# A change to a kernel

A Trainium2 kernel in raw Bass. Each change is traced through the code before it is run; then its result is given, and at the end why.

## The inputs

The reference program's inputs, by name, type and shape:

~~~text
x: float32 [6250, 32]
src: int32 [200000]
dst: int32 [200000]
edge_attr_3: float32 [200000, 3]
edge_attr_32: float32 [200000, 32]
L0_gnn_W: float32 [512, 32]
L0_gnn_b: float32 [32]
L1_gnn_w: float32 [4, 32, 32]
L1_gnn_fc_w: float32 [1, 64]
L1_gnn_fc_b: float32 [1]
L1_gnn_bias: float32 [32]
L2_gnn_W1a: float32 [32, 128]
L2_gnn_b1a: float32 [128]
L2_gnn_W2a: float32 [128, 32]
L2_gnn_b2a: float32 [32]
L2_gnn_W1b: float32 [32, 128]
L2_gnn_b1b: float32 [128]
L2_gnn_W2b: float32 [128, 32]
L2_gnn_b2b: float32 [32]
L3_gnn_lin0_w: float32 [32, 32]
L3_gnn_lin0_b: float32 [32]
L3_gnn_en1_w: float32 [128, 32]
L3_gnn_en1_b: float32 [128]
L3_gnn_en2_w: float32 [1024, 128]
L3_gnn_en2_b: float32 [1024]
L3_gnn_conv_bias: float32 [32]
L3_gnn_gru_wih: float32 [96, 32]
L3_gnn_gru_whh: float32 [96, 32]
L3_gnn_gru_bih: float32 [96]
L3_gnn_gru_bhh: float32 [96]
~~~

## The kernel

This version passes the check below. Parts that the changes do not touch are left out, as marked.

~~~python
import concourse.bass as bass
from concourse import mybir
from contextlib import ExitStack
F32 = mybir.dt.float32
I32 = mybir.dt.int32
I16 = mybir.dt.int16
ALU = mybir.AluOpType
ACT = mybir.ActivationFunctionType
AXX = mybir.AxisListType.X
P = 128
D = 32
ROW = 40
# ... lines 13 to 15 left out
EH = 128
STEPS = 6
U = 4
Q = 4
# ... lines 20 to 25 stand in the diff
RING = 8
class Kit:
    pass
class Steps:
    def __init__(self, engine, sem, base=0):
        self.engine, self.sem, self.base, self.n = engine, sem, base, 0
# ... lines 32 to 39 left out
def shapes(n_nodes, n_edges):
# ... lines 41 to 58 left out
    group = P // NEAR
# ... lines 60 to 65 left out
def each_turn(engine, first, end, turn, join=JOIN):
    whole = (end - first) // join
# ... lines 68 to 71 left out
    for i in range(first + whole * join, end):
# ... lines 73 to 87 left out
        last = k.nc.tensor.matmul(flat[:, b * 512:(b + 1) * 512], k.zeros[:, 0:P], k.zeros[:, :],
                                  start=True, stop=True)
    last.then_inc(done, 1)
def layernorm_relu(k, step, x, h, big, small, squares_summed, scaled):
    v = k.nc.vector
    wide = [P, k.NB, D]
    step(v.tensor_reduce(small[:, 0, :], x[:, :, :], AXX, ALU.add))
# ... lines 95 to 97 left out
    step(v.tensor_reduce(small[:, 1, :], big[:, :, :], AXX, ALU.add))
# ... lines 99 to 106 left out
def load_and_prepare(k, a):
    nc = k.nc
    with ExitStack() as ctx:
        sb = lambda n, s, d=F32: ctx.enter_context(nc.sbuf_tensor(n, s, d))
        sem = semaphores(k, ctx)
# ... lines 112 to 125 left out
        pad_made, turned, steps = sem("pad_made"), sem("turned"), sem("prep_steps")
# ... lines 127 to 130 left out
        def _(sp):
# ... lines 132 to 155 left out
            for j in range(NEAR):
                load(k.en2_b[j * D:(j + 1) * D, :], a["L3_gnn_en2_b"].rearrange("(i o) -> i o", o=D))
# ... lines 158 to 171 left out
        def _(pool):
# ... lines 173 to 179 left out
            step(nc.gpsimd.memset(k.ident[:, :], 0.0))
            step(nc.gpsimd.memset(k.ones[:, :], 1.0))
            step(nc.gpsimd.affine_select(out=k.ident[:, :], in_=k.ident[:, :], compare_op=ALU.not_equal,
# ... lines 183 to 186 left out
        def _(pe):
# ... lines 188 to 190 left out
            for c in range(8):
                flip(tp[:, c // 4, c % 4 * P:c % 4 * P + P], en2_rows[:, c, :], k.ident[:, :])
            flip(tp[0:D, 2, 0:EH], en1_rows[:, :], k.ident[:, :])
            for s in range(2):
                flip(tp[0:D, 2, P + s * 96:P + s * 96 + 96], gru_rows[:, s, :], k.ident[0:96, 0:96])
            flip(tp[0:D, 3, 0:D], lin_rows[:, :], k.ident[0:D, 0:D]).then_inc(turned, 1)
        @block.vector
        def _(dve):
# ... lines 199 to 204 left out
            for s in range(2):
                step(v.tensor_tensor(w1_fc[:, :, :], w1_rows[:, :, :],
                                     fc[:, s * D:s * D + D].unsqueeze(1).to_broadcast([D, HEADS, D]), ALU.mult))
                step(v.tensor_reduce(k.wa[:, s * HEADS:(s + 1) * HEADS], w1_fc[:, :, :], AXX, ALU.add))
            step(v.tensor_tensor(k.gate_b[:, 0:2 * D], gru_b[:, 0, 0:2 * D], gru_b[:, 1, 0:2 * D], ALU.add))
            step(v.tensor_copy(k.gate_b[:, 2 * D:4 * D].rearrange("p (s f) -> p s f", s=2), gru_b[:, :, 2 * D:3 * D]))
            layernorm_relu(k, step, k.X, k.H, big, small, squares_summed, scaled)
            dve.wait_ge(turned, 1)
            for c in range(8):
# ... lines 214 to 219 stand in the diff
            step(v.tensor_copy(k.lin[:, :], tp[0:D, 3, 0:D]))
def place_tiles(k, sb, nc, ctx, s):
    T1 = k.TC + 1
    part = sb("part", [P, T1], I32)
# ... lines 224 to 227 left out
    tiles, last, start = sb("tiles", [P, k.NB]), sb("last", [P, k.NB]), sb("start", [P, k.NB])
# ... lines 229 to 231 left out
    mask = sb("mask", [P, T1]) if s else ctx.enter_context(nc.psum_tensor(f"mask{s}", [P, 2048], F32))
    sums = ctx.enter_context(nc.psum_tensor(f"count_sums{s}", [P, 512], F32))
    return part, rank, low, scanned, count, tiles_i, tiles, last, start, tile_no, ended, of_tile, of_tile_i, mask, sums
def place_key(k, dve, step, s, tiles, counted, summed, numbered, table):
    v = k.nc.vector
    T1 = k.TC + 1
    part, rank, low, scanned, count, tiles_i, tile, last, start, tile_no, ended, of_tile, of_tile_i, mask, sums = tiles
# ... lines 239 to 244 left out
    dve.wait_ge(summed, 1)
# ... lines 246 to 266 left out
    step(v.tensor_reduce(of_tile[:, :], ended[:, :, :], AXX, ALU.add))
# ... lines 268 to 270 left out
    step(v.tensor_copy(part[:, :], rank[:, :]))
    step(v.tensor_scalar(k.keys[:, :], part[:, :], P - 1, None, ALU.bitwise_and))
    step(v.tensor_scalar(part[:, :], part[:, :], 7, None, ALU.logical_shift_right))
    step(v.tensor_copy(low[:, :], k.keys[:, :]))
    step(v.tensor_copy(rank[:, :], part[:, :]))
    step(v.scalar_tensor_tensor(low[:, :], low[:, :], float(k.NT), rank[:, :], ALU.mult, ALU.add))
    step(v.tensor_copy(k.place[s][:, :], low[:, :]))
def store_blocks(k, sp, s, of_tile_i, table, tabled):
    nc = k.nc
    sp.wait_ge(table, 1)
    with nc.allow_non_contiguous_dma(reason="a small table is turned"):
# ... lines 282 to 285 left out
def count_up(k, pe, count, sums, counted, summed):
    pe.wait_ge(counted, 1)
    k.nc.tensor.matmul(sums[:, 0:k.NB], k.ones[:, :], count[:, :], start=True, stop=True)
    k.nc.tensor.matmul(sums[:, P:P + k.NB], k.below[:, :], count[:, :], start=True, stop=True).then_inc(summed, 1)
# ... lines 290 to 292 left out
def place_edges(k, a):
    nc, s = k.nc, 1
    T1 = k.TC + 1
    with ExitStack() as ctx:
        sb = lambda n, sh, d=F32: ctx.enter_context(nc.sbuf_tensor(f"p1_{n}", sh, d))
        sem = semaphores(k, ctx, "p1_")
        keys = sb("keys", [P, 2, T1], I32)
        tiles = place_tiles(k, sb, nc, ctx, s)
        part, count, tile_no, of_tile_i, sums = tiles[0], tiles[4], tiles[9], tiles[12], tiles[14]
        loaded, cleared, counted, summed = sem("keys_in"), sem("keys_cleared"), sem("counted"), sem("summed")
# ... lines 303 to 315 left out
        def _(pe):
            count_up(k, pe, count, sums, counted, summed)
        @block.vector
        def _(dve):
# ... lines 320 to 324 left out
            for h in (1, 0):
                step(v.tensor_scalar(part[:, :], keys[:, h, :], 7, None, ALU.logical_shift_right))
                step(v.tensor_copy(k.hi[:, h, :], part[:, :]))
                step(v.tensor_copy(k.words[:, :, h], keys[:, h, :]))
                step(v.tensor_scalar(part[:, :], keys[:, h, :], P - 1, None, ALU.bitwise_and))
                step(v.tensor_copy(k.words[:, :, 2 + h], part[:, :]))
            place_key(k, dve, step, s, tiles, counted, summed, numbered, table)
def refine_tiles(k, ctx):
# ... lines 333 to 339 left out
    f.PIECES = 4
    f.PIECE = NT // f.PIECES
    assert f.PIECE * f.PIECES == NT and f.PIECE * TAIL == 2 * NT
    sb = lambda n, sh, d=F32: ctx.enter_context(nc.sbuf_tensor(f"f_{n}", sh, d))
# ... lines 344 to 353 left out
    f.part, f.blk_i = sb("part", [P, NT], I32), sb("blk_i", [P, k.BC * P], I32)
    f.blk_of_i, f.blk_of = sb("blk_of_i", [P, k.BC], I32), sb("blk_of", [P, k.BC])
    f.in_block, f.number, f.before = sb("in_block", [P, k.BC, NB]), sb("number", [P, 1]), sb("before", [P, P])
# ... lines 357 to 362 left out
    f.nodes = sb("nodes", [P, k.IC, NEAR])
    f.chunk, f.passed_by, f.chunk_i = sb("chunk", [P, f.FC]), sb("passed_by", [P, f.FC]), sb("chunk_i", [P, f.FC], I32)
    f.ps = ctx.enter_context(nc.psum_tensor("f_ps", [P, 4096], F32))
    sem = semaphores(k, ctx, "f_")
    f.loaded, f.words_in, f.numbered = sem("loaded"), sem("words_in"), sem("numbered")
    f.masked, f.counted, f.sized = sem("masked"), sem("counted"), sem("sized")
    f.summed, f.based, f.steps = sem("summed"), sem("based"), sem("steps")
# ... lines 370 to 374 left out
def refine_load(k, sp, f):
    nc, s = k.nc, 1
    sp.dma_start(f.blk_i[:, :], k.block_dram[s:s + 1, :].to_broadcast([P, k.BC * P])).then_inc(f.loaded, 16)
    with nc.allow_non_contiguous_dma(reason="a small table is turned, and the first words of rows are read"):
# ... lines 379 to 383 left out
def refine_store(k, sp, f):
    nc = k.nc
    sp.wait_ge(f.listed, 1)
    with nc.allow_non_contiguous_dma(reason="small tables are turned"):
# ... lines 388 to 392 left out
    for n in range(f.PIECES):
# ... lines 394 to 397 left out
    for h in range(3):
        sp.wait_ge(f.tail_kept[h], (f.PIECES - h + 2) // 3 * 16)
# ... lines 400 to 406 left out
def refine_sum(k, pe, f):
# ... lines 408 to 417 left out
        last = mm(ps[0:NB, 2048:2048 + KINDS], f.in_block[0:w, g, :], f.totals[0:w, g * KINDS:(g + 1) * KINDS], start=g == 0, stop=g == GT - 1)
    last.then_inc(f.summed, 1)
    pe.wait_ge(f.sized, 2)
    mm(ps[0:NB, 2560:2560 + KINDS], k.ones[0:NB, 0:NB], f.held[0:NB, :], start=True, stop=True)
    mm(ps[0:NB, 3072:3072 + KINDS], k.below[0:NB, 0:NB], f.held[0:NB, :], start=True, stop=True).then_inc(f.summed, 1)
# ... lines 423 to 439 left out
def refine_rank(k, dve, f):
    v, s = k.nc.vector, 1
    NT, NW, NB, GT, KINDS, FC, ps = k.NT, k.NW, k.NB, f.GT, f.KINDS, f.FC, f.ps
    step = Steps(dve, f.steps)
    low, padding, tmp, part, place, along, keep, mask = f.low, f.padding, f.tmp, f.part, f.place, f.along, f.keep, f.mask
# ... lines 445 to 450 left out
    step(v.tensor_copy(part[:, :], tmp))
    step(v.tensor_scalar(part[:, :], part[:, :], 2, None, ALU.logical_shift_right))
    step(v.tensor_copy(f.kind, part[:, :]))
# ... lines 454 to 456 left out
    step(v.scalar_tensor_tensor(tmp, place[:, :], float(NEAR), low, ALU.mult, ALU.add))
    step(v.scalar_tensor_tensor(tmp, f.kind, float(NEAR * (NB - 1)), tmp, ALU.mult, ALU.add))
# ... lines 459 to 481 left out
    dve.wait_ge(f.summed, 1)
    step(v.tensor_copy(f.held[0:NB, :], ps[0:NB, 2048:2048 + KINDS]))
    dve.sem_inc(f.sized, 1)
    dve.wait_ge(f.summed, 2)
# ... lines 486 to 507 left out
    for laid, what in zip(f.laid, (start, first)):
        v.tensor_tensor(laid[0:NB, :].rearrange("p (b w) -> p b w", w=SUB), what[0:NB, 0:SUB].unsqueeze(1).to_broadcast(bands),
                        k.ident[0:NB, 0:NB].unsqueeze(2).to_broadcast(bands), ALU.mult).then_inc(f.bands, 1)
    finer = f.blk_i[:, 0:NT]
    step(v.tensor_copy(part[:, :], place[:, :]))
    step(v.tensor_scalar(finer, part[:, :], P - 1, None, ALU.bitwise_and))
    step(v.tensor_scalar(part[:, :], part[:, :], 7, None, ALU.logical_shift_right))
    step(v.tensor_copy(along, finer))
    step(v.tensor_copy(tmp, part[:, :]))
# ... lines 517 to 530 left out
    step(v.tensor_scalar(node[:, :], opened[:, :], float(NEAR), -float(NEAR), ALU.mult, ALU.add))
# ... lines 532 to 535 left out
    wide = [P, k.IC, NEAR]
    step(v.tensor_tensor(f.nodes[:, :, :], node[:, :].unsqueeze(2).to_broadcast(wide), k.iota[:, 0:NEAR].unsqueeze(1).to_broadcast(wide), ALU.add))
# ... lines 538 to 546 left out
    for n in range(f.PIECES):
# ... lines 548 to 552 left out
        wide = [P, f.PIECE, NEAR]
        v.tensor_copy(whole[:, :, E_SRC - EH], k.other[s][:, at]).then_inc(f.tail_made, 1)
        v.tensor_copy(whole[:, :, E_TO - EH], place[:, at]).then_inc(f.tail_made, 1)
        v.tensor_tensor(rows[:, :, E_DST - EH:E_DST - EH + NEAR], f.ends[:, at].unsqueeze(2).to_broadcast(wide),
                        k.iota[:, 0:NEAR].unsqueeze(1).to_broadcast(wide), ALU.subtract).then_inc(f.tail_made, 1)
def sort_edges(k, a, s):
    nc = k.nc
    C = 11
    turns = k.TC // (2 * C)
    assert turns * 2 * C == k.TC
    with ExitStack() as ctx:
        sb = lambda n, sh, d=F32: ctx.enter_context(nc.sbuf_tensor(f"s{s}_{n}", sh, d))
        sem = semaphores(k, ctx, f"s{s}_")
# ... lines 566 to 573 left out
        EACH = C * 16
        base = [0, 0] if s else [EACH * turns + 16, EACH * turns]
        if s:
            tiles = place_tiles(k, sb, nc, ctx, 0)
            count, tile_no, of_tile_i, sums = tiles[4], tiles[9], tiles[12], tiles[14]
            counted, summed = sem("counted"), sem("summed")
# ... lines 580 to 603 left out
        def _(pe):
            if s:
                count_up(k, pe, count, sums, counted, summed)
# ... lines 607 to 618 left out
        def _(pool):
# ... lines 620 to 638 left out
            pool.wait_ge(sent[0], base[0] + EACH * turns + 16)
            pool.wait_ge(sent[1], base[1] + EACH * turns)
        @block.scalar
        def _(act):
            a_ = nc.scalar
            def pack(h, at, n, parts=P):
                a_.activation(rows[h][0:parts, 0:n, 0:4], k.words[0:parts, at, :], ACT.Copy)
                a_.activation(rows[h][0:parts, 0:n, W_A3:W_A3 + 3], attr3[0:parts, at, :], ACT.Copy)
                a_.activation(to[h][0:parts, 0:n], k.place[s][0:parts, at], ACT.Copy).then_inc(packed, 1)
            def turn(i, opening=False):
                for h in range(2):
                    if not opening:
                        act.wait_ge(sent[h], EACH * i + base[h])
# ... lines 652 to 659 left out
            act.wait_ge(sent[0], EACH * turns + base[0])
            act.sem_inc(free, 1)
            pack(0, slice(k.TC, k.TC + 1), 1, k.REM)
def read_sorted(k):
    nc = k.nc
    C = k.NT // Q // Q
    with ExitStack() as ctx:
        sb = lambda n, s, d=F32: ctx.enter_context(nc.sbuf_tensor(n, s, d))
        sem = semaphores(k, ctx)
# ... lines 669 to 757 left out
def project_nodes(k, name, src, rhs, width, sinks, sink, finish=None, store=None):
    nc, G = k.nc, k.G
    with ExitStack() as ctx:
        sb = lambda n, s, d=F32: ctx.enter_context(nc.sbuf_tensor(f"{name}_{n}", s, d))
        pb = lambda n, s: ctx.enter_context(nc.psum_tensor(f"{name}_{n}", s, F32))
        sem = semaphores(k, ctx, f"{name}_")
        group, flat = sb("group", [P, G, D]), sb("flat", [D, G * P])
        turned_ps, product = pb("turned_ps", [D, 1024]), pb("product", [P, 512])
        copied, turned, flattened = sem("copied"), sem("turned"), sem("flattened")
# ... lines 767 to 769 left out
        def _(pool):
            with pool.Fori(0, k.NG) as g:
                pool.wait_ge(turned, g + 1)
                nc.gpsimd.tensor_copy(group[:, :, :], src[:, bass.ds(g * G, G), :]).then_inc(copied, 1)
        @block.tensor
        def _(pe):
            pe.sem_inc(turned, 1)
            with pe.Fori(0, k.NG) as g:
# ... lines 778 to 780 left out
                last.then_inc(turned, 1)
# ... lines 782 to 788 left out
        def _(act):
            act.sem_inc(multiplied, 1)
            with act.Fori(0, k.NG) as g:
                act.wait_ge(turned, g + 2)
                act.wait_ge(multiplied, g + 1)
                nc.scalar.activation(flat[:, :], turned_ps[:, 0:G * P], ACT.Copy).then_inc(flattened, 1)
# ... lines 795 to 816 left out
def harmonic_table(k):
    nc, G = k.nc, k.G
    with ExitStack() as ctx:
        sb = lambda n, s, d=F32: ctx.enter_context(nc.sbuf_tensor(n, s, d))
        sem = semaphores(k, ctx)
# ... lines 822 to 824 left out
        copied, turned, flattened = sem("t0_copied"), sem("t0_turned_s"), sem("t0_flattened")
# ... lines 826 to 829 left out
        def _(pool):
            with pool.Fori(0, k.NG) as g:
                pool.wait_ge(turned, g + 1)
                nc.gpsimd.tensor_copy(group[:, :, :], k.H[:, bass.ds(g * G, G), :]).then_inc(copied, 1)
        @block.tensor
        def _(pe):
            pe.sem_inc(turned, 1)
            pe.sem_inc(taken, 6)
            with pe.Fori(0, k.NG) as g:
# ... lines 839 to 841 left out
                last.then_inc(turned, 1)
# ... lines 843 to 848 left out
        def _(act):
            with act.Fori(0, k.NG) as g:
                act.wait_ge(turned, g + 2)
                act.wait_ge(taken, g * G + 6)
                nc.scalar.activation(flat[:, :], turned_ps[:, 0:G * P], ACT.Copy).then_inc(flattened, 1)
# ... lines 854 to 868 left out
def gather_all(k, pool, s, free, copied, passed, started, index, table, into, landed, base, before=0, written=None):
# ... lines 870 to 874 left out
    def turn(i, opening=False):
# ... lines 876 to 899 left out
    turn(0, opening=True)
# ... lines 901 to 904 left out
        last = k.nc.scalar.activation(hot[:, u, :], k.iota[:, :], ACT.Abs, bias=k.neglo[s][:, bass.ds(c * U + u, 1)])
# ... lines 906 to 913 left out
def harmonic_layer(k):
    nc, s = k.nc, 1
    with ExitStack() as ctx:
        sb = lambda n, sh, d=F32: ctx.enter_context(nc.sbuf_tensor(n, sh, d))
        pb = lambda n, sh: ctx.enter_context(nc.psum_tensor(n, sh, F32))
        sem = semaphores(k, ctx)
# ... lines 920 to 926 left out
        turned = [sb(f"h_turned{q}", [D + 1, U * P]) for q in range(2)]
# ... lines 928 to 956 left out
        def _(act):
# ... lines 958 to 961 left out
            def turn(i):
                for q in range(Q):
# ... lines 964 to 968 left out
                    nc.scalar.activation(harm_ps[q % 2][:, 0:U * NY], harm[q][:, :, :].rearrange("p u j -> p (u j)"), ACT.Copy).then_inc(spread, 1)
                    act.wait_ge(flipped, c + 1)
                    nc.scalar.activation(turned[q % 2][0:D, :], turned_ps[:, :], ACT.Copy).then_inc(flat, 1)
# ... lines 972 to 983 left out
        def _(pe):
# ... lines 985 to 999 left out
            def sum_up(i, q):
                c = i * Q + q
                at = blocks_of(k, pe, s, c)
                pe.wait_ge(made, c + 1)
                pe.wait_ge(msg_made, c + 3)
                for u in range(U):
                    last = nc.tensor.matmul(sums[:, bass.ds(at[u] * D, D)], hot[q][:, u, :], msg[q][:, u, :],
                                            start=False, stop=True, skip_group_check=True)
                last.then_inc(free, 1)
# ... lines 1009 to 1021 left out
        def _(dve):
            v = nc.vector
            for h in range(2):
                v.memset(turned[h][D:D + 1, :], 1.0).then_inc(ones_set, 1)
            dve.sem_inc(msg_made, 2)
            dve.sem_inc(multiplied, Q)
            def turn(i):
                for q in range(Q):
# ... lines 1030 to 1040 left out
                    v.tensor_reduce(msg[q][:, :, :].rearrange("p u o -> p (u o)"),
                                    product[q % 2][:, :, :].rearrange("p u (o j) -> p (u o) j", j=NY), AXX, ALU.add).then_inc(msg_made, 1)
# ... lines 1043 to 1049 left out
def attention_tables(k):
    nc = k.nc
    with ExitStack() as ctx:
        sb = lambda n, s, d=F32: ctx.enter_context(nc.sbuf_tensor(n, s, d))
        sem = semaphores(k, ctx)
# ... lines 1055 to 1059 left out
        steps, ready, turned, reduced, spread_s, stored = (sem(f"at_{n}") for n in ("steps", "ready", "turned", "reduced", "spread", "stored"))
# ... lines 1061 to 1063 left out
        def _(dve):
# ... lines 1065 to 1069 left out
            v.tensor_reduce(least[:, 0:1], moved[:, :, :].rearrange("p b h -> p (b h)"), AXX, ALU.min).then_inc(ready, 1)
            dve.wait_ge(turned, 1)
            v.tensor_reduce(row[:, 0:1], ps[0:1, 0:P], AXX, ALU.min).then_inc(reduced, 1)
# ... lines 1073 to 1077 left out
        def _(pe):
            pe.wait_ge(ready, 1)
            nc.tensor.transpose(ps[0:1, 0:P], least[:, 0:1], k.ident[:, :]).then_inc(turned, 1)
# ... lines 1081 to 1087 left out
def attention_maxima(k):
    nc, s = k.nc, 0
    HALF, PAIRS, F = U // 2, 2, D + HEADS
    with ExitStack() as ctx:
        sb = lambda n, sh, d=F32: ctx.enter_context(nc.sbuf_tensor(n, sh, d))
        pb = lambda n, sh: ctx.enter_context(nc.psum_tensor(n, sh, F32))
        sem = semaphores(k, ctx)
# ... lines 1095 to 1124 left out
        def _(act):
            nc.scalar.activation(ident_ps[:, 0:P], k.ident[:, :], ACT.Copy).then_inc(ident_made, 1)
# ... lines 1127 to 1150 left out
        def _(dve):
# ... lines 1152 to 1161 left out
            def take(i, q, h):
                c = i * Q + q
                dve.wait_ge(spread_s, c * PAIRS + (Q * PAIRS + h + 1))
                v.tensor_reduce(best[q % 2][:, h * HALF * HEADS:(h + 1) * HALF * HEADS],
                                spread_ps[h][:, :, :].rearrange("p u (h e) -> p (u h) e", h=HEADS), AXX, ALU.max).then_inc(taken, 1)
# ... lines 1167 to 1211 left out
def attention_layer(k):
# ... lines 1213 to 1215 left out
    with ExitStack() as ctx:
        sb = lambda n, sh, d=F32: ctx.enter_context(nc.sbuf_tensor(n, sh, d))
        pb = lambda n, sh: ctx.enter_context(nc.psum_tensor(n, sh, F32))
        sem = semaphores(k, ctx)
# ... lines 1220 to 1232 left out
        near, made, turned, flat, owned, steps, summed = (
            sem(f"a_{n}") for n in ("near", "made", "turned", "flat", "owned", "steps", "summed"))
        scored, powered, loaded, reached, added = (sem(f"a_{n}") for n in ("scored", "powered", "loaded", "reached", "added"))
# ... lines 1236 to 1240 left out
        def _(sp):
# ... lines 1242 to 1253 left out
            turn(0, opening=True)
# ... lines 1255 to 1270 left out
        def _(act):
            a_ = nc.scalar
# ... lines 1273 to 1278 left out
            def flatten(i, q):
                c = i * Q + q
                act.wait_ge(turned, c + 1)
                a_.activation(cold[q % 2][:, :, :].rearrange("p u e -> p (u e)"), turned_ps[q % 2][:, :], ACT.Copy).then_inc(flat, 1)
            def power(i, q):
                act.wait_ge(scored, i * Q + (q + 3))
                a_.activation(load[q][:, :, HEADS * D:W], score[:, q % 2, :, :], ACT.Exp).then_inc(powered, 1)
# ... lines 1286 to 1300 left out
        def _(pe):
            t_ = nc.tensor
            def turn_over(i, q):
# ... lines 1304 to 1306 left out
                for u in range(U):
                    last = t_.transpose(turned_ps[q % 2][:, u * P:(u + 1) * P], hot[q][:, u, :], k.ident[:, :])
                last.then_inc(turned, 1)
            def fetch_own(i, q):
# ... lines 1311 to 1314 left out
                for u in range(U):
                    last = t_.matmul(own_ps[q % 2][:, u * 2 * HEADS:(u + 1) * 2 * HEADS], cold[q % 2][:, u, :],
                                     k.own[:, bass.ds(at[u], 1), :].rearrange("p a h -> p (a h)"), start=True, stop=True)
                last.then_inc(owned, 1)
            def sum_up(i, q):
                c = i * Q + q
                pe.wait_ge(loaded, c + (Q + 1))
                pe.wait_ge(added, c + 1)
                for u in range(U):
                    last = t_.matmul(sums[q % 2][:, u, 0:W], hot[q][:, u, :], load[q][:, u, :], start=True, stop=True)
                last.then_inc(reached, 1)
            def turn(i, first=False):
                for q in range(Q):
# ... lines 1328 to 1330 left out
                    if q >= 2 or not first:
                        sum_up(*ago(i, q, 2))
# ... lines 1333 to 1336 left out
            sum_up(k.TURNS - 1, Q - 2)
            sum_up(k.TURNS - 1, Q - 1)
        @block.vector
        def _(dve):
# ... lines 1341 to 1364 left out
            def add(i, q):
                c = i * Q + q
                step = Steps(dve, summed, c * U)
# ... lines 1368 to 1372 left out
                dve.sem_inc(added, 1)
# ... lines 1374 to 1381 left out
            dve.sem_inc(added, 2)
# ... lines 1383 to 1386 left out
            end = k.TURNS - 1
            weigh(end, Q - 2)
            add(end, Q - 3)
            rate(end, Q - 1)
            weigh(end, Q - 1)
            add(end, Q - 2)
            add(end, Q - 1)
def attention_output(k):
    nc, G = k.nc, k.G
    with ExitStack() as ctx:
        sb = lambda n, s, d=F32: ctx.enter_context(nc.sbuf_tensor(n, s, d))
        sem = semaphores(k, ctx)
# ... lines 1399 to 1403 left out
        ready, turned, flattened, multiplied, steps = (sem(f"o_{n}") for n in ("ready", "turned_s", "flattened", "multiplied", "steps"))
# ... lines 1405 to 1429 left out
        def _(pe):
            with pe.Fori(0, k.NG) as g:
                pe.wait_ge(ready, g + 1)
                for j in range(G):
                    last = nc.tensor.transpose(turned_ps[:, j * P:(j + 1) * P], group[:, j, :], k.ident[:, :])
                last.then_inc(turned, 1)
# ... lines 1436 to 1440 left out
        def _(act):
            with act.Fori(0, k.NG) as g:
                act.wait_ge(turned, g + 1)
                nc.scalar.activation(flat[:, :], turned_ps[:, 0:G * P], ACT.Copy).then_inc(flattened, 1)
            layernorm_root(k, act, small, squares_summed, scaled)
def node_networks(k):
    nc, G = k.nc, k.G
    half = G * P // 2
    with ExitStack() as ctx:
        sb = lambda n, s, d=F32: ctx.enter_context(nc.sbuf_tensor(n, s, d))
        sem = semaphores(k, ctx)
# ... lines 1452 to 1457 left out
        copied, turned, flattened, first_done, first_made, second_done, steps, stored = (
# ... lines 1459 to 1461 left out
        def _(pool):
            with pool.Fori(0, k.NG) as g:
                pool.wait_ge(turned, g + 1)
                nc.gpsimd.tensor_copy(group[:, :, :], k.H[:, bass.ds(g * G, G), :]).then_inc(copied, 1)
        @block.tensor
        def _(pe):
            pe.sem_inc(turned, 1)
            pe.sem_inc(steps, 2)
            with pe.Fori(0, k.NG) as g:
                pe.wait_ge(copied, g + 1)
                for j in range(G):
                    last = nc.tensor.transpose(turned_ps[:, j * P:(j + 1) * P], group[:, j, :], k.ident[:, :])
                last.then_inc(turned, 1)
# ... lines 1475 to 1488 left out
        def _(act):
            with act.Fori(0, k.NG) as g:
                act.wait_ge(turned, g + 2)
                nc.scalar.activation(flat[:, :], turned_ps[:, 0:G * P], ACT.Copy).then_inc(flattened, 1)
# ... lines 1493 to 1509 left out
def gating_layer(k):
    nc, W = k.nc, 2 * D
    with ExitStack() as ctx:
        sb = lambda n, sh, d=F32: ctx.enter_context(nc.sbuf_tensor(n, sh, d))
        pb = lambda n, sh: ctx.enter_context(nc.psum_tensor(n, sh, F32))
        sem = semaphores(k, ctx)
# ... lines 1516 to 1528 left out
        summed, added = (sem(f"g_{n}") for n in ("summed", "added"))
# ... lines 1530 to 1567 left out
        def _(pe):
            def sum_up(s, i, q):
                n = i * Q + q
                pe.wait_ge(made, n + (s * chunks + 1))
                pe.wait_ge(gated_s, n + (s * chunks + 1 + Q))
                pe.wait_ge(added, n + (s * chunks + 1))
                for u in range(U):
                    last = nc.tensor.matmul(sums[q % 2][:, u * W:(u + 1) * W], hot[q][:, u, :], load[q][:, u, :],
                                            start=True, stop=True)
                last.then_inc(free, 1)
            pe.sem_inc(free, Q)
            for s in range(2):
                def turn(i):
                    for q in range(Q):
                        sum_up(s, i, q)
                each_turn(pe, 0, k.TURNS, turn)
        @block.vector
        def _(dve):
# ... lines 1586 to 1591 left out
            def add(s, i, q):
                n = i * Q + q
                step = Steps(dve, summed, (n + s * chunks) * U + 1)
# ... lines 1595 to 1599 left out
                dve.sem_inc(added, 1)
            dve.sem_inc(added, 2)
            dve.sem_inc(gated_s, Q)
            v.memset(total[:, :, :], 0.0).then_inc(summed, 1)
            dve.wait_ge(summed, 1)
            end = k.TURNS - 1
            for s in range(2):
                def turn(i, opening=False):
                    for q in range(Q):
                        if q >= 1 or not opening:
                            gate(s, *ago(i, q, 1))
                        if q >= 3 or not opening:
                            add(s, *ago(i, q, 3))
                turn(0, opening=True)
                each_turn(dve, 1, k.TURNS, turn)
                gate(s, end, Q - 1)
                for q in range(Q - 3, Q):
                    add(s, end, q)
# ... lines 1618 to 1627 left out
def edge_conditioned_layer(k, out):
    nc, G = k.nc, k.G
    chunks, B, IG = k.LAST, k.BATCHES, k.IGROUPS
    W = 2 * D
    FULL = EH + 1
    PER = P // NEAR
    EACH = PER // U
# ... lines 1635 to 1641 stand in the diff
        slots, need = sb("e_slots", [1, k.NI], I32), sb("e_need", [1, k.NI // PAIR], I32)
        base, free = sb("e_base", [1, IG], I32), sb("e_free", [1, chunks], I32)
        nodes = sb("e_nodes", [P, k.NI])
        base_i, local, base_f = sb("e_base_i", [P, IG], I32), sb("e_local", [P, IG]), sb("e_base_f", [P, IG])
        ring = sb("e_ring", [P, RING * U, EROW])
        got = sb("e_got", [P, RING * U, D])
        spread = [sb(f"e_spread{b}", [P, U, NEAR * D]) for b in range(4)]
# ... lines 1649 to 1654 stand in the diff
        state = sb("e_state", [P, k.NB, D])
        flat = [sb(f"e_flat{h}", [W + 1, G * P]) for h in range(2)]
        gates = [sb(f"e_gates{h}", [P, G, W]) for h in range(2)]
        fresh = [sb(f"e_fresh{h}", [P, G, D]) for h in range(2)]
# ... lines 1659 to 1661 left out
        sum_ps = ctx.enter_context(nc.psum_tensor("e_sum_ps", [P, 1024], F32))
        landed = k.landed_last
        tables_in, tables_made = sem("e_tables_in"), sem("e_tables_made")
        loaded = [sem(f"e_loaded{q}") for q in range(RING)]
# ... lines 1666 to 1673 stand in the diff
        cleared, looked, begun = sem("e_cleared"), sem("e_looked"), sem("e_begun")
# ... lines 1675 to 1681 stand in the diff
            _, at = nc.values_load_multi_w_load_instructions(
                slots[0:1, bass.ds(first, PAIR)], engines=(engine.engine,), min_val=0, max_val=RING * U - 1,
                skip_runtime_bounds_check_because="a slot is a tile's number modulo the slots of the ring")
            return at
        @block.sync
        def _(sp):
            n = k.NI
            with nc.allow_non_contiguous_dma(reason="small tables"):
                sp.dma_start(slots[:, :], k.item_dram[0][0:n].rearrange("(a n) -> a n", a=1)).then_inc(tables_in, 16)
                sp.dma_start(need[:, :], k.item_dram[1][0:n].rearrange("(a n e) -> a n e", a=1, e=PAIR)[:, :, PAIR - 1]).then_inc(tables_in, 16)
                each_base = k.item_dram[2][0:n].rearrange("(a n e) -> a n e", a=1, e=PER)[:, :, 0]
                sp.dma_start(base[:, :], each_base).then_inc(tables_in, 16)
                sp.dma_start(base_i[:, :], each_base.to_broadcast([P, IG])).then_inc(tables_in, 16)
                sp.dma_start(free[:, :], k.free_dram[0:chunks].rearrange("(a n) -> a n", a=1)).then_inc(tables_in, 16)
                sp.dma_start(nodes[:, :], k.node_dram[0:n].rearrange("(a n) -> a n", a=1).to_broadcast([P, n])).then_inc(tables_in, 16)
                sp.dma_start(local[:, :], k.near_dram[0:n, :].rearrange("(g e) j -> (e j) g", e=PER)).then_inc(tables_in, 16)
# ... lines 1698 to 1706 left out
            def turn(r, i, many=RING, opening=False):
                _, least = nc.values_load_multi_w_load_instructions(
                    free[0:1, bass.ds(i * RING, many)], engines=(sp.engine,), min_val=1, max_val=B + 4)
                for q in range(many):
# ... lines 1711 to 1713 left out
                    elif not opening:
                        arrive(r, i - 1, q - LEAD + RING)
            with sp.Fori(0, STEPS) as r:
                turn(r, 0, opening=True)
# ... lines 1718 to 1746 left out
        def _(act):
            a_ = nc.scalar
            a_.preload_act_table_set("sigmoid_and_others")
            act.dma_start(rows_of(k.round_table), k.H[:, :, :]).then_inc(t_stored, 16)
            def take_outer(r, t, n):
                m, h = r * B + t * (2 * EACH) + n, n // EACH
                act.wait_ge(done, m + 5)
                act.wait_ge(turned_s, m + 1)
                if n % EACH == 0:
                    act.wait_ge(plain_made, r * IG + 2 * t + (h + 1))
                at = n % EACH * U
                a_.activation(outer[h][:, at:at + U, :],
                              outer_ps[:, n % 2 * 1024:(n % 2 + 1) * 1024].rearrange("p (x f) -> p x f", x=U)[:, :, 0:FULL],
                              ACT.Copy).then_inc(outer_out, 1)
            def take_turned(r, t, n):
                m, h = r * B + t * (2 * EACH) + n, n // EACH
                act.wait_ge(turned_s, m + (2 * EACH + 1))
                if n % EACH == 0:
                    act.wait_ge(summed, r * IG + 2 * t + (h + 1))
                at = n % EACH * (U * NEAR)
# ... lines 1767 to 1775 stand in the diff
                for n in range(2 * EACH):
                    take_outer(r, t, n)
                    if n >= 1:
                        take_turned(r, t, n - 1)
                    elif not opening:
# ... lines 1781 to 1796 stand in the diff
                    act.wait_ge(r_turned, r * k.NG + (g + 1))
                    a_.activation(flat[g % 2][D:W, :], turned_ps[g % 2][0:D, :], ACT.Copy).then_inc(r_flat, 1)
                def squash(g):
                    act.wait_ge(r_done, r * k.NG + (g + 1))
                    if g >= 2:
                        act.wait_ge(r_next, r * k.NG + (g - 1 + OPENING))
                    a_.activation(gates[g % 2][:, :, :], gates_ps[g % 2].rearrange("p (j f) -> p j f", f=P)[:, :, 0:W],
                                  ACT.Sigmoid).then_inc(r_squashed, 1)
                def freshen(g):
                    act.wait_ge(r_fresh, r * k.NG + (g + 1))
                    a_.activation(fresh[g % 2][:, :, :], fresh[g % 2][:, :, :], ACT.Tanh).then_inc(r_tanh, 1)
# ... lines 1808 to 1811 left out
                act.wait_ge(added, (r + 1) * IG + 1)
# ... lines 1813 to 1827 left out
        def _(pe):
            t_ = nc.tensor
            def multiply(r, t, n, at):
                m = r * B + t * (2 * EACH) + n
                pe.wait_ge(spread_made, m + 1)
                pe.wait_ge(outer_out, m + 1)
                for x in range(U):
                    to = n % 2 * 1024 + x * 256
                    last = t_.matmul(outer_ps[:, to:to + FULL], spread[n % 4][:, x, :],
                                     ring[:, bass.ds(at[x], 1), 0:FULL].rearrange("p a f -> p (a f)"), start=True, stop=True)
                last.then_inc(done, 1)
            def turn_over(r, t, n):
                m, h = r * B + t * (2 * EACH) + n, n // EACH
                pe.wait_ge(outer_out, m + 3)
                pe.wait_ge(turned_out, m + 1)
                for x in range(U):
                    to = n % 2 * 512 + x * P
                    last = t_.transpose(turn_ps[:, to:to + P], outer[h][:, n % EACH * U + x, 0:P], k.ident[:, :])
                last.then_inc(turned_s, 1)
            def sum_up(r, t, h, piece):
# ... lines 1848 to 1859 stand in the diff
                pe.wait_ge(hot_made, g + 1)
                pe.wait_ge(added, g + 1)
                t_.matmul(total_ps, msg[h][:, :], hot[h][:, :], start=True, stop=True).then_inc(added_up, 1)
            def turn(r, t, opening=False):
                for n in range(2 * EACH):
                    if n % 2 == 0:
                        at = slots_of(pe, t * (2 * PER) + n * U)
                    multiply(r, t, n, at[n % 2 * U:(n % 2 + 1) * U])
                    if n >= 1:
# ... lines 1869 to 1884 stand in the diff
                pe.wait_ge(r_next, r * k.NG + OPENING)
                pe.sem_inc(begun, 1)
                turn(r, 0, opening=True)
                each_turn(pe, 1, IG // 2, lambda t: turn(r, t), JOIN // 2)
# ... lines 1889 to 1896 stand in the diff
                        last = t_.transpose(turned_ps[g % 2][0:D, j * P:(j + 1) * P], state[:, g * G + j, :], k.ident[:, :])
                    last.then_inc(r_turned, 1)
                lay_flat(0)
                for g in range(k.NG):
# ... lines 1901 to 1905 left out
                    if g == 1:
                        pe.wait_ge(added, (r + 1) * IG + 1)
                    if g >= 2:
                        pe.wait_ge(r_fresh, r * k.NG + (g - 1))
                    for j in range(G):
                        last = t_.matmul(gates_ps[g % 2][:, j * P:(j + 1) * P], flat[g % 2][:, j * P:(j + 1) * P], k.rgru[:, :],
# ... lines 1912 to 1914 left out
        def _(dve):
            v = nc.vector
            def expand(r, t, n, at):
                m = r * B + t * (2 * EACH) + n
                dve.wait_ge(done, m + 1)
                wide = [P, NEAR, D]
                for x in range(U):
                    item = t * (2 * PER) + (n * U + x)
                    ends = ring[:, bass.ds(at[x], 1), E_DST:E_DST + NEAR].rearrange("p a f -> p (a f)")
                    last = v.scalar_tensor_tensor(
                        spread[n % 4][:, x, :].rearrange("p (j i) -> p j i", j=NEAR),
# ... lines 1926 to 1928 left out
            def mark(r, t, h):
                g = 2 * t + h
                dve.wait_ge(added_up, r * IG + (g + 1))
                v.tensor_scalar(hot[h][:, :], k.iota[:, :], local[:, bass.ds(g, 1)], None, ALU.is_equal).then_inc(hot_made, 1)
# ... lines 1933 to 1939 stand in the diff
            def add(r, t, h):
                g = 2 * t + h
                _, at = nc.values_load_multi_w_load_instructions(
                    base[0:1, bass.ds(g, 1)], engines=(dve.engine,), min_val=0, max_val=k.NP - NEAR,
                    skip_runtime_bounds_check_because="the first node of a window, and windows hold all nodes")
                dve.wait_ge(added_up, r * IG + (g + 3))
                to = total[:, bass.ds(at[0], P)]
                v.tensor_tensor(to, to, total_ps, ALU.add).then_inc(added, 1)
            def turn(r, t, opening=False):
                for n in range(2 * EACH):
                    if n % 2 == 0:
                        at = slots_of(dve, t * (2 * PER) + n * U)
                        least = dve.value_load(need[0:1, bass.ds(t * EACH + n // 2, 1)], min_val=1, max_val=chunks)
                        dve.wait_ge(ready, least + r * chunks)
                    expand(r, t, n, at[n % 2 * U:(n % 2 + 1) * U])
                    if n == EACH + 5:
                        mark(r, t, 0)
                        part_plain(r, t, 0)
# ... lines 1958 to 1964 stand in the diff
            step(v.tensor_copy(base_f[:, :], base_i[:, :]))
            step(v.tensor_tensor(local[:, :], local[:, :], base_f[:, :], ALU.subtract))
            SETUP = step.n
            v.tensor_copy(state[:, :, :], k.H[:, :, :]).then_inc(r_next, 1)
# ... lines 1969 to 1971 left out
            dve.sem_inc(plain_made, 2)
            dve.sem_inc(added, 1)
            dve.wait_ge(r_next, OPENING)
            dve.sem_inc(tables_made, 1)
            with dve.Fori(0, STEPS) as r:
# ... lines 1977 to 1979 left out
                turn(r, 0, opening=True)
                each_turn(dve, 1, IG // 2, lambda t: turn(r, t), JOIN // 2)
                mark(r, IG // 2 - 1, 1)
                part_plain(r, IG // 2 - 1, 1)
                for h in range(2):
                    add(r, IG // 2 - 1, h)
# ... lines 1986 to 2005 left out
def build(nc, a, out):
# ... lines 2007 to 2019 left out
    k.node_dram, k.near_dram = dram("item_nodes", [k.IC * P]), dram("item_near", [k.IC * P, NEAR])
# ... lines 2021 to 2023 left out
    with ExitStack() as ctx:
        sb = lambda n, s, d=F32: ctx.enter_context(nc.sbuf_tensor(n, s, d))
        k.X = sb("X", [P, k.NB, D])
        k.H = sb("H", [P, k.NB, D])
        k.iota, k.ident, k.ones, k.below = (sb(n, [P, P]) for n in ("iota", "ident", "ones", "below"))
        k.zeros = sb("zeros", [P, 512])
        k.w0, k.b0 = sb("w0", [D, NY * D]), sb("b0", [P, D])
        k.wa, k.w1, k.fcb, k.b1 = sb("wa", [D, 2 * HEADS]), sb("w1", [P, D]), sb("fcb", [P, 1]), sb("b1", [P, D])
        k.w2in, k.b2in = sb("w2in", [D, 2, 128]), sb("b2in", [128, 2])
# ... lines 2033 to 2039 stand in the diff
        k.sent = [ctx.enter_context(nc.semaphore(f"sent{h}")) for h in range(2)]
        k.padded = ctx.enter_context(nc.semaphore("padded"))
        k.landed_base = 0
        with ExitStack() as sorted_s:
# ... lines 2044 to 2047 left out
            with ExitStack() as inner:
                k.words = inner.enter_context(nc.sbuf_tensor("words", [P, k.TC + 1, 4], F32))
                k.place = [inner.enter_context(nc.sbuf_tensor("place0", [P, k.TC + 1], F32)), None]
                with ExitStack() as ranking:
                    k.pad = ranking.enter_context(nc.sbuf_tensor("pad", [P, k.NT // Q // Q, ROW], F32))
                    load_and_prepare(k, a)
                    k.place[1] = ranking.enter_context(nc.sbuf_tensor("place1", [P, k.TC + 1], F32))
# ... lines 2055 to 2094 left out
~~~

## The check

Each version is built for the chip and then run in the instruction-level simulator with its race detector on. The run must end, and the outputs must be finite and agree with the reference within bounds. A version can fail by a data race, a semaphore race, a deadlock, NaN or inf, wrong values, a read of memory that it has not written, or a refusal by the build. The simulator fills memory that was never written with NaN and refuses most reads of bytes that still belong to an earlier tile. The race detector takes semaphore waits and drains, with what follows from them, as order. Queue order serves between TensorE's matmuls and transposes, except in the row-tile case below; on another engine it does not order a compute instruction's write after an earlier compute instruction's read, whatever the distance. It also counts as data races, when nothing orders them, two engines on one PSUM bank and 32-partition quadrant, reads included; two matmuls from different row tiles of one tiling mode into one bank and quadrant; and two Pool instructions in which different Q7 cores both read or both write the same 16 partitions, the cores being counted from each operand's start partition. A wait on an engine's compute instruction covers its earlier compute instructions. Most reads of SBUF or PSUM bytes last written under another tensor's name are refused, padding included.

## Change 1, to the kernel above

~~~diff
--- before.py
+++ after.py
@@ -20,6 +20,7 @@
 JOIN = 4
 SUB = 32
 NEAR = 4
+COLS = 4
 EROW = 136
 E_ONE, E_SRC, E_DST, E_TO = EH, EH + 1, EH + 2, EH + 6
 TAIL = EROW - EH
@@ -214,6 +215,7 @@
                 step(v.tensor_copy(k.w2[:, c * P:(c + 1) * P], tp[:, c // 4, c % 4 * P:c % 4 * P + P]))
             step(v.tensor_copy(k.en1[0:D, :], tp[0:D, 2, 0:EH]))
             step(v.tensor_reduce(k.of_near[:, :], k.ident[:, :].rearrange("p (j i) -> p j i", j=NEAR), AXX, ALU.add))
+            step(v.tensor_reduce(k.fold[:, :], k.ident[:, :].rearrange("p (c o) -> p o c", c=COLS), AXX, ALU.add))
             step(v.tensor_copy(k.rgru[0:D, 0:3 * D], tp[0:D, 2, P:P + 96]))
             step(v.tensor_copy(k.rgru[D:2 * D, 0:2 * D], tp[0:D, 2, P + 96:P + 96 + 2 * D]))
             step(v.tensor_copy(k.rgru[D:2 * D, 3 * D:4 * D], tp[0:D, 2, P + 96 + 2 * D:P + 192]))
@@ -1635,7 +1637,7 @@
     PAIR = 2 * U
     LEAD = 3
     whole, rest = chunks // RING, chunks % RING
-    PIECES = 5
+    PIECES = {3: 0, 5: 1}
     with ExitStack() as ctx:
         sb = lambda n, sh, d=F32: ctx.enter_context(nc.sbuf_tensor(n, sh, d))
         sem = semaphores(k, ctx)
@@ -1649,6 +1651,7 @@
         outer = [sb(f"e_outer{h}", [P, PER, FULL]) for h in range(2)]
         turned = [sb(f"e_turned{h}", [P, D, PER * NEAR]) for h in range(2)]
         plain = [sb(f"e_plain{h}", [P, PER, NEAR]) for h in range(2)]
+        part = [sb(f"e_part{h}", [P, PER * NEAR]) for h in range(2)]
         msg = [sb(f"e_msg{h}", [P, D]) for h in range(2)]
         hot = [sb(f"e_hot{h}", [P, P]) for h in range(2)]
         total = sb("e_total", [D, k.NP + P])
@@ -1666,8 +1669,8 @@
         ready, started = sem("e_ready"), sem("e_started")
         spread_made, done, outer_out, turned_s, turned_out = (
             sem(f"e_{n}") for n in ("spread_made", "done", "outer_out", "turned_s", "turned_out"))
-        plain_made, summed, msg_out, hot_made, added_up, added = (
-            sem(f"e_{n}") for n in ("plain_made", "summed", "msg_out", "hot_made", "added_up", "added"))
+        plain_made, summed, part_out, folded, msg_out, hot_made, added_up, added = (
+            sem(f"e_{n}") for n in ("plain_made", "summed", "part_out", "folded", "msg_out", "hot_made", "added_up", "added"))
         t_stored = sem("et_stored")
         r_turned, r_flat, r_done, r_squashed, r_fresh, r_tanh, r_next, r_steps = (
             sem(f"er_{n}") for n in ("turned", "flat", "done", "squashed", "fresh", "tanh", "next", "steps"))
@@ -1675,7 +1678,7 @@
         OPENING = 4
         turned_ps = [outer_ps[:, 0:G * P], outer_ps[:, 1024:1024 + G * P]]
         gates_ps = [turn_ps[:, 0:G * P], sum_ps[:, 0:G * P]]
-        msg_ps, total_ps = sum_ps[:, 0:D], sum_ps[0:D, 512:512 + P]
+        part_ps, total_ps, msg_ps = sum_ps[:, 0:PER * NEAR], sum_ps[0:D, 512:512 + P], sum_ps[:, 512 + P:512 + P + D]
         block = ctx.enter_context(nc.Block())
         n_out = out.shape[0]
         def slots_of(engine, first):
@@ -1767,9 +1770,14 @@
                 a_.activation(turned[h][:, :, at:at + U * NEAR],
                               turn_ps[:, n % 2 * 512:(n % 2 + 1) * 512].rearrange("p (x i) -> p i x", i=D),
                               ACT.Copy).then_inc(turned_out, 1)
+            def take_part(r, t, h):
+                g = r * IG + 2 * t + h
+                act.wait_ge(summed, g + 3)
+                act.wait_ge(folded, g + 1)
+                a_.activation(part[h][:, :], part_ps, ACT.Copy).then_inc(part_out, 1)
             def take_msg(r, t, h):
                 g = r * IG + 2 * t + h
-                act.wait_ge(summed, g + 3)
+                act.wait_ge(folded, g + 3)
                 act.wait_ge(added_up, g + 1)
                 a_.activation(msg[h][:, :], msg_ps, ACT.Copy).then_inc(msg_out, 1)
             def turn(r, t, opening=False):
@@ -1781,16 +1789,22 @@
                         take_turned(r, t - 1, 2 * EACH - 1)
                     if n % EACH == 0 and not opening:
                         take_msg(r, t - 1, n // EACH)
+                    if n == EACH + 6:
+                        take_part(r, t, 0)
+                    if n == 6 and not opening:
+                        take_part(r, t - 1, 1)
             act.sem_inc(outer_out, 2)
             act.sem_inc(turned_out, 2)
+            act.sem_inc(part_out, 1)
             act.sem_inc(msg_out, 1)
             act.wait_ge(tables_made, 1)
             with act.Fori(0, STEPS) as r:
                 turn(r, 0, opening=True)
                 each_turn(act, 1, IG // 2, lambda t: turn(r, t), JOIN // 2)
                 take_turned(r, IG // 2 - 1, 2 * EACH - 1)
-                for h in range(2):
-                    take_msg(r, IG // 2 - 1, h)
+                take_msg(r, IG // 2 - 1, 0)
+                take_part(r, IG // 2 - 1, 1)
+                take_msg(r, IG // 2 - 1, 1)
                 def flatten(g):
                     at = total[:, 0:k.NP].rearrange("d (w b j) -> d b w j", w=SUB, j=NEAR)[:, g * G:(g + 1) * G, :, :]
                     a_.activation(flat[g % 2][0:D, :].rearrange("d (b w j) -> d b w j", w=SUB, j=NEAR), at, ACT.Relu, bias=k.conv_b[:, 0:1])
@@ -1848,12 +1862,21 @@
                 g = r * IG + 2 * t + h
                 if piece == 0:
                     pe.wait_ge(turned_out, r * B + t * (2 * EACH) + ((h + 1) * EACH + 2))
-                    pe.wait_ge(msg_out, g + 1)
-                for i in range(D * piece // PIECES, D * (piece + 1) // PIECES):
-                    t_.matmul(msg_ps, turned[h][:, i, :], k.w2[:, i * D:(i + 1) * D], start=i == 0, stop=False)
-                if piece == PIECES - 1:
-                    pe.wait_ge(plain_made, g + 3)
-                    t_.matmul(msg_ps, plain[h][:, :, :].rearrange("p x j -> p (x j)"), k.en2_b[:, :], start=False, stop=True).then_inc(summed, 1)
+                    pe.wait_ge(part_out, g + 1)
+                for i in range(D * piece // len(PIECES), D * (piece + 1) // len(PIECES)):
+                    c = i % COLS
+                    last = t_.matmul(part_ps[c * D:(c + 1) * D, :], k.w2[:, i * D:(i + 1) * D], turned[h][:, i, :],
+                                     start=i < COLS, stop=i >= D - COLS, tile_position=(0, c * D))
+                if piece == len(PIECES) - 1:
+                    last.then_inc(summed, 1)
+            def fold(r, t, h):
+                g = r * IG + 2 * t + h
+                pe.wait_ge(part_out, g + 2)
+                pe.wait_ge(msg_out, g + 1)
+                pe.wait_ge(added, g + 1)
+                t_.matmul(msg_ps, part[h][:, :], k.fold[:, :], start=True, stop=False)
+                pe.wait_ge(plain_made, g + 3)
+                t_.matmul(msg_ps, plain[h][:, :, :].rearrange("p x j -> p (x j)"), k.en2_b[:, :], start=False, stop=True).then_inc(folded, 1)
             def add_up(r, t, h):
                 g = r * IG + 2 * t + h
                 pe.wait_ge(msg_out, g + 2)
@@ -1869,16 +1892,21 @@
                         turn_over(r, t, n - 1)
                     elif not opening:
                         turn_over(r, t - 1, 2 * EACH - 1)
-                    if n % EACH == EACH - PIECES and not opening:
+                    if n % EACH == 1 and not opening:
                         add_up(r, t - 1, n // EACH)
-                    if n % EACH >= EACH - PIECES:
+                    if n % EACH in PIECES:
                         if n >= EACH:
-                            sum_up(r, t, 0, n % EACH - (EACH - PIECES))
+                            sum_up(r, t, 0, PIECES[n % EACH])
                         elif not opening:
-                            sum_up(r, t - 1, 1, n - (EACH - PIECES))
+                            sum_up(r, t - 1, 1, PIECES[n])
+                    if n == 2 * EACH - 1:
+                        fold(r, t, 0)
+                    if n == EACH - 1 and not opening:
+                        fold(r, t - 1, 1)
             pe.sem_inc(done, 4)
             pe.sem_inc(turned_s, 2 * EACH)
             pe.sem_inc(summed, 2)
+            pe.sem_inc(folded, 2)
             pe.sem_inc(added_up, 2)
             pe.wait_ge(tables_made, 1)
             with pe.Fori(0, STEPS) as r:
@@ -1889,8 +1917,9 @@
                 end = IG // 2 - 1
                 turn_over(r, end, 2 * EACH - 1)
                 add_up(r, end, 0)
-                for piece in range(PIECES):
+                for piece in PIECES.values():
                     sum_up(r, end, 1, piece)
+                fold(r, end, 1)
                 add_up(r, end, 1)
                 def lay_flat(g):
                     for j in range(G):
@@ -1933,7 +1962,7 @@
             def part_plain(r, t, h):
                 g = 2 * t + h
                 dve.wait_ge(outer_out, r * B + g * EACH + (EACH + 2))
-                dve.wait_ge(summed, r * IG + (g + 1))
+                dve.wait_ge(folded, r * IG + (g + 1))
                 wide = [P, PER, NEAR]
                 v.tensor_tensor(plain[h][:, :, :], outer[h][:, :, EH].unsqueeze(2).to_broadcast(wide),
                                 k.of_near[:, :].unsqueeze(1).to_broadcast(wide), ALU.mult).then_inc(plain_made, 1)
@@ -1958,7 +1987,7 @@
                     if n == 5 and not opening:
                         mark(r, t - 1, 1)
                         part_plain(r, t - 1, 1)
-                    if n % EACH == EACH - 1 and not opening:
+                    if n % EACH == 5 and not opening:
                         add(r, t - 1, n // EACH)
             dve.wait_ge(tables_in, 112)
             step = Steps(dve, r_steps)
@@ -2033,7 +2062,7 @@
         k.w2out, k.b2out = sb("w2out", [128, 2, D]), sb("b2out", [P, 2, D])
         k.lin, k.lin_b, k.en1 = sb("lin", [D, D]), sb("lin_b", [P, D]), sb("en1", [D + 1, EH])
         k.w2, k.en2_b, k.conv_b = sb("w2", [EH, D * D]), sb("en2_b", [P, D]), sb("conv_b", [D, 1])
-        k.of_near = sb("of_near", [P, NEAR])
+        k.of_near, k.fold = sb("of_near", [P, NEAR]), sb("fold", [P, D])
         k.rgru, k.gate_b = sb("rgru", [2 * D + 1, 4 * D]), sb("gate_b", [P, 4 * D])
         k.landed = [ctx.enter_context(nc.semaphore(f"landed{q}")) for q in range(Q)]
         k.landed_last = [ctx.enter_context(nc.semaphore(f"landed_last{q}")) for q in range(RING)]
~~~

### Trace

**Step 1. The hunks in order.**
- `COLS = 4` is new.
- Prep: one `tensor_reduce` of `k.ident` into `k.fold` [128, 32].
- `PIECES` becomes `{3: 0, 5: 1}`.
- `part[h]` [128, 128] joins the SBUF buffers.
- Semaphores `part_out` and `folded` are new.
- PSUM: `part_ps` is `sum_ps[:, 0:128]` (first bank, A). `total_ps` stays at columns 512:640 and `msg_ps` moves to 640:672, both in the second bank (B).
- ScalarE: `take_part` is new, and `take_msg` now waits on `folded`. Turns, openings and tail are extended.
- TensorE: `sum_up` uses four column tiles, `fold` is new, and `add_up` moves to n % 8 == 1.
- VectorE: `part_plain` waits on `folded`, and `add` moves to n % 8 == 5.
- `k.fold` is allocated.

**Step 2. Values.** Here EACH = 8, PER = 32, and a turn has n = 0..15. The old sum had `turned[:, i, :]` stationary and `w2` moving, giving msg[p, o]. The new one swaps them: part[32c+o, p] sums over i with i % 4 == c.

`k.fold` views `ident` as "p (c o) -> p o c" and reduces c, so row q holds a one at o = q % 32. `fold` then gives msg[p, o] = sum over c of part[32c+o, p], the old sum, and adds the bias term through `plain` and `en2_b`. `i` runs 0..15 and 16..31, so all 32 terms occur once.

**Step 3. Does one column tile's start erase another?** i = 0, 1, 2, 3 have start=True and write partitions 0-31, 32-63, 64-95 and 96-127 of bank A. The Trainium skill's PSUM page states that the cleared zero region is one bank by the quadrants written, and that groups in different quadrants are independent. Then i = 4 accumulates in quadrant 0 with its bits still set. The groups stay open between pieces, but the transposes and multiplies in between go to `turn_ps` and `outer_ps`, and no `fold` or `add_up` goes to bank A.

**Step 4. Operand rules.** Stationary `w2[:, i*D:(i+1)*D]` has K = 128, M = 32. Moving has 128 columns. The position (0, 32c) agrees with operands starting at partition 0 and the output at 32c, as the TensorE page requires. All use the whole row range, so no two row tiles meet in one bank. The last matmul's `summed` covers its predecessors, since matmuls complete in program order. `part_ps` is 512 bytes wide and `msg_ps` ends at column 672 of 1024.

**Step 5. Counts for group g = r*IG + 2t + h.**

| semaphore | opening | after g |
|---|---|---|
| summed, folded, added_up, plain_made | 2 | g+3 |
| part_out, msg_out, added | 1 | g+2 |

The opening of `plain_made` is VectorE's `dve.sem_inc(plain_made, 2)`, that of `added` is 1. Each new name is incremented by one engine only, so no foreign increment can satisfy a wait.

**Step 6. Bank A and `part`.** `sum_up` g waits `part_out` g+1: the read of g-1 is over. `take_part` g waits `summed` g+3, its own sum, and `folded` g+1, fold g-2, the last reader of `part[h]`. For g = 0 these are 1, 3 and 1. `gates_ps[1]` also lies in bank A. Its writer waits `added` (r+1)*IG+1, which follows every fold, hence every `take_part`. The next round opens after `r_next`.

**Step 7. Bank B, now with two tenants.** Can VectorE read `total_ps` while TensorE folds or ScalarE reads `msg_ps`?
- `fold` g waits `added` g+1, so `add` g-1 is done, and `msg_out` g+1, so `take_msg` g-1 is done.
- `take_msg` g waits `folded` g+3, hence follows `add` g-1.
- `add_up` g waits `msg_out` g+2, so ScalarE has left the bank.
- `add` g waits `added_up`.

The users form a chain: fold g, take_msg g, add_up g, add g, fold g+1. `add_up` starts after `fold`'s group closed, so its clear in quadrant 0 destroys nothing still needed.

**Step 8. Other buffers.** `turned[h]` is still read only by `sum_up`, and `take_turned` waits `summed` g+1, sum g-2. `plain[h]` is now read by `fold`, and `part_plain` waits `folded` g+1, matching the moved reader. `msg[h]` is freed by `added_up` g+1. `fold` waits `plain_made` g+3 before its second matmul.

**Step 9. Middle trip for deadlock.**
- ScalarE n=0: `take_turned(15)` and `take_msg(t-1,0)`, whose fold was at TensorE n=15 before.
- TensorE n=1: `add_up(t-1,0)`; its mark was VectorE n=13 before.
- TensorE n=3, 5: `sum_up(t-1,1)`; `turned_out` comes from ScalarE n=0, `part_out` from ScalarE n=14 before.
- VectorE n=5: mark, `part_plain(t-1,1)`, then `add(t-1,0)`, which needs only TensorE n=1.
- ScalarE n=6: `take_part(t-1,1)` after TensorE n=5.
- TensorE n=7: `fold(t-1,1)` needs ScalarE n=6 and VectorE n=5.
- ScalarE n=8: `take_msg(t-1,1)`; TensorE n=9: `add_up(t-1,1)`.
- TensorE n=11, 13: `sum_up(t,0)`, with `take_turned(7)` at ScalarE n=8 and `part_out` from n=6.
- VectorE n=13: `part_plain(t,0)`, then `add(t-1,1)`, needing TensorE n=9.
- ScalarE n=14: `take_part(t,0)`; TensorE n=15: `fold(t,0)`.

Does a multiply hide a cycle? Multiply n needs expand n and `take_outer` n-2. At n=7 it needs expand 7, after VectorE's wait on TensorE n=1. `take_outer` 14 needs multiply 14, which precedes the fold at n=15. Every edge points to earlier work.

**Step 10. Ends.** In the opening turn, ScalarE n=14, TensorE n=11, 13 and 15 and VectorE n=13 act on group 0 alone, with opening counts met. At the tail, TensorE does turn_over, `add_up(end,0)`, both pieces, fold, `add_up(end,1)`. ScalarE does `take_turned`, `take_msg` 0, `take_part` 1, `take_msg` 1. VectorE marks, makes `plain`, adds 0, adds 1. `fold(end,1)` needs `add(end,0)`, which needs `add_up(end,0)`, issued earlier. The tail drains.

**Step 11. Space and first writes.** `part` adds 1024 bytes and `k.fold` 128 bytes per partition; the total cannot be formed. `k.fold` is written in prep, beside `of_near` from the same `ident`, under `step`. `part[h]` is wholly written before its fold.

**Step 12. Weighing.** No fault follows from the printed lines. The riskiest new access is `msg_ps` sharing bank B with `total_ps`; `pe.wait_ge(added, g + 1)` in `fold` together with `msg_out` g+2 in `add_up` closes it. Remaining doubt lies with the treatment of four groups open in one bank and with SBUF space. The expectation is that the version passes.

Verdict before the run: it passes the check (chance of passing: 84 in 100).

### Result

The version passed the check. It also gave the right result on a Trainium2 chip.

## Why change 1 passed

A near version failed with a data race:

~~~text
PsumBankConflict: PSUM bank conflict (core 0): PE WRITE(e_sum_ps) and the earlier DVE READ(e_sum_ps) both use PSUM bank 7, partitions 0-31, and nothing orders them: the earlier instruction is DVE instruction #16319 and engine PE is only synchronized with DVE instructions through #16318.
Prior Instruction I-27759 : DVE TensorTensor out=[dt.float32@e_total_set:R[DVE_tmp_27762][[6400, 32], [1, 128]]] in=[dt.float32@e_total_set:R[DVE_tmp_27762][[6400, 32], [1, 128]], dt.float32@e_sum_ps_set+512:[[1024, 32], [1, 128]]] op=AluOpType.add  update:S[e_added]++1
[cut]
~~~

From that version to this one:

~~~diff
--- before.py
+++ after.py
@@ -1874,4 +1874,5 @@
                 pe.wait_ge(part_out, g + 2)
                 pe.wait_ge(msg_out, g + 1)
+                pe.wait_ge(added, g + 1)
                 t_.matmul(msg_ps, part[h][:, :], k.fold[:, :], start=True, stop=False)
                 pe.wait_ge(plain_made, g + 3)
@@ -1987,5 +1988,5 @@
                         mark(r, t - 1, 1)
                         part_plain(r, t - 1, 1)
-                    if n % EACH == EACH - 1 and not opening:
+                    if n % EACH == 5 and not opening:
                         add(r, t - 1, n // EACH)
             dve.wait_ge(tables_in, 112)
~~~

In the new layout `msg_ps` and `total_ps` share one PSUM bank and partitions 0-31, so `fold` on TensorE can meet VectorE's `add`, which reads `total_ps`. `pe.wait_ge(added, g + 1)` in `fold` prevents it. `added` opens at 1, so g + 1 means that add g-1 has finished. Then `folded`, `msg_out` and `added_up` chain fold g, `take_msg` g, `add_up` g, add g.

The near version lacked that wait. Its message names a PE write to `e_sum_ps` and the DVE `TensorTensor` that increments `e_added`, in bank 7, partitions 0-31. The PE instruction is cut; likely it is `fold`'s first matmul. PE was ordered only through #16318, and the read is #16319. That fits `add` at `EACH - 1`, behind expand 7, whose completion multiply 7 awaits (likely; the increment is left out).

With `n % EACH == 5`, multiplies 6 and 7 already wait on work behind `add`. That would not serve the tail: there `add(end, 0)` follows `part_plain`, and `fold(end, 1)` starts before its `plain_made` wait, so the explicit wait is needed (not run).

The deciding rule, two engines on one bank and quadrant needing an order, is in the message and the Trainium skill's PSUM page.

The trace in hindsight. The forecast was right. Step 7 decided it: it named the two tenants of the second bank in the group loop and built the chain on `added` g+1, the very wait that the near version lacked. Recounted: with `added` opening at 1, g+1 means add g-1 done; with `folded` opening at 2, g+3 means fold g done.

The middle trip in step 9 relies on the increment behind `spread_made`, which is left out, and step 6 on the left-out increments of `r_next`.

The result settles the doubts of step 12: the check takes the four column-tile groups open in one bank, and SBUF space suffices. The chip run gave the right result too.

To carry over. When a change moves a matmul output into a PSUM bank where another engine reads a different tile, check that the new writer waits on that reader's completion in the loop and in the tail, because disjoint columns of one bank and quadrant still collide.
